# A change to a kernel

A Trainium2 kernel in raw Bass. Each change is traced through the code before it is run; then its result is given, and at the end why.

## The inputs

The reference program's inputs, by name, type and shape:

~~~text
x: float32 [8, 512, 256]
cond_256: float32 [8, 64]
L0_cond_attn_gamma_w: float32 [256, 64]
L0_cond_attn_beta_w: float32 [256, 64]
L0_cond_W_q: float32 [256, 256]
L0_cond_W_k: float32 [256, 256]
L0_cond_W_v: float32 [256, 256]
L0_cond_W_o: float32 [256, 256]
L0_cond_attn_alpha_w: float32 [256, 64]
L0_cond_ffn_gamma_w: float32 [256, 64]
L0_cond_ffn_beta_w: float32 [256, 64]
L0_cond_gate_w: float32 [1024, 256]
L0_cond_hidden_w: float32 [1024, 256]
L0_cond_out_w: float32 [256, 1024]
L0_cond_out_b: float32 [256]
L0_cond_ffn_alpha_w: float32 [256, 64]
L1_cond_weight: float32 [256]
L1_cond_bias: float32 [256]
L1_cond_lin_w: float32 [256, 64]
L1_cond_lin_b: float32 [256]
~~~

## The kernel

This version passes the check below. Parts that the changes do not touch are left out, as marked.

~~~python
from contextlib import ExitStack
import concourse.bass as bass
from concourse import mybir
F32 = mybir.dt.float32
F32R = mybir.dt.float32r
ALU = mybir.AluOpType
ACT = mybir.ActivationFunctionType
AX = mybir.AxisListType
P = 128
B = 8
T = 512
D = 256
KC = D // P
TT = T // P
NH = 16
DH = D // NH
HG = 4
NG = NH // HG
DT = 64
# ... lines 20 to 23 left out
SCALE = (NH / D) ** 0.5
UNITS = NG * TT
TAB = 3
PRO = ["COEF", "TR0", "TR1", "Q0", "K0", "Q1", "K1", "V0", "V1", "MT0"]
# ... lines 28 to 38 left out
def job_base(b, first):
    return len(PRO) if first else len(PRO) + N_FIRST - N_MID + N_MID * b
def job_no(b, first, last, op):
    return job_base(b, first) + list(jobs_of(first, last).values()).index(op)
def attention_phase(nc, dram, tensors):
    x_all, tab, coef, ident, ss2, rstd2 = (tensors[k] for k in ("x_all", "tab", "coef", "ident", "ss2", "rstd2"))
    wo_hi, wo_lo, o_raw, o_c, d_c, on_hi, on_lo, wo_t, raw = (
        tensors[k] for k in ("wo_hi", "wo_lo", "o_raw", "o_c", "d_c", "on_hi", "on_lo", "wo_t", "raw"))
    with ExitStack() as ctx:
        def sb(name, shape, dt=F32):
            return ctx.enter_context(nc.sbuf_tensor(name, shape, dt))
        def sem(name):
            return ctx.enter_context(nc.semaphore(name))
        cond = sb("cond", [DT + 1, B])
        cond_rep = sb("cond_rep", [DT + 1, B, P])
        d_s = sb("d_s", [P, 2, DS])
        w_hi = sb("w_hi", [P, KC, 3, D], F32R)
        w_lo = sb("w_lo", [P, KC, 3, D], F32R)
        ss1 = sb("ss1", [P, B * TT])
        rstd1 = sb("rstd1", [P, B * TT])
        junk = sb("junk", [P, D])
        xhat = raw[:, 0:TT * D].rearrange("p (t n) -> p t n", n=D)
        y_n = raw[:, TT * D:2 * TT * D].rearrange("p (k n) -> p k n", n=T)
        v_st = raw[:, 2 * TT * D:].rearrange("p (g t i d) -> p g t i d", g=NG, t=TT, i=HG)
        n_hi = sb("n_hi", [P, KC, T], F32R)
# ... lines 64 to 70 left out
        m_hl = sb("m_hl", [2 * HG * 2, 2, P], F32R)
# ... lines 72 to 74 left out
        ada_w = flat[0:DT + 1, 1, 0:7 * D].rearrange("p (i n) -> p i n", n=D)
        ps_s = ctx.enter_context(nc.psum_tensor("ps_s", [P, HG, T], F32))
        ps_m = ctx.enter_context(nc.psum_tensor("ps_m", [P, 2, T], F32))
        ps_o = ctx.enter_context(nc.psum_tensor("ps_o", [P, T], F32))
        ps_j = ctx.enter_context(nc.psum_tensor("ps_j", [P, T], F32))
# ... lines 80 to 95 stand in the diff
        omul_r = sem("omul_r"); ohi_r = sem("ohi_r"); olo_r = sem("olo_r")
        job_full = sem("job_full"); job_free = sem("job_free"); sp_waited = sem("sp_waited"); ffn_in = sem("ffn_in")
        ms2 = sem("ms2"); root2 = sem("root2"); rstd2_r = sem("rstd2_r")
        ow_w = sem("ow_w"); pool_waited = sem("pool_waited")
        block = ctx.enter_context(nc.Block())
        @block.sync
# ... lines 102 to 110 stand in the diff
                for i in range(2):
                    rows = stack_d[i, c].rearrange("j (r t n) -> (j r) t n", t=4, n=T)
                    sp.dma_start(rows[:, 3, :], o_raw[:, i, :]).then_inc(pad_written, 16)
            sp.wait_ge(pad_written, 64)
            def wait(semaphore, value):
                sp.wait_ge(semaphore, value)
                sp.sem_inc(sp_waited, 1)
            def stack_write(nb, c):
                for i, terms in enumerate(((qk_hi, qk_lo, qk_hi), (qk_hi, qk_hi, qk_lo))):
                    wait(qk_lo_r, 4 * nb + 2 * c + i + 1)
                    rows = stack_d[i, c].rearrange("j (r t n) -> (j r) t n", t=4, n=T)
# ... lines 122 to 124 left out
            def stack_read(nb, g, reuse):
                if reuse:
                    wait(av_done, UNITS * (nb - 1) + TT * (g + 1))
                for i, dst in enumerate((qs, ks)):
                    src = stack_d[i, g // 2, 2 * (g % 2):2 * (g % 2) + 2].rearrange("j (r n) -> r j n", n=T)
# ... lines 130 to 138 left out
            for b in range(2, B):
                sp.dma_start(x_all[:, b], dram["x"][b]).then_inc(x_in, 16)
            for g in range(NG - 1):
                v_copy(0, g)
                wait(v_in, 16 * (g + 1))
            def batch(b, first, last):
                nb = b + 1
                if not first:
                    stack_read(b, 3, True)
                    wait(stack_in, 128 * (b + 1))
                v_copy(b, 3)
                wait(v_in, 64 * (b + 1))
                if last:
                    wait(job_full, job_base(b, first))
                    gh_raw = raw[:].rearrange("p (k i n) -> p k i n", k=KC, i=2)
                    for i, name in enumerate(("gate", "hidden")):
                        sp.dma_start(gh_raw[:, :, i, :], dram[name].rearrange("(k p) n -> p k n", p=P)).then_inc(ffn_in, 16)
                    sp.wait_ge(ffn_in, 32)
                    return
                stack_write(nb, 0)
                for g in range(3):
                    if g == 2:
                        stack_write(nb, 1)
                    stack_read(nb, g, True)
                    wait(stack_in, 32 * (NG * nb + g + 1))
                    v_copy(nb, g)
                    wait(v_in, 16 * (NG * nb + g + 1))
            batch(0, True, False)
            with sp.Fori(1, B - 1) as b:
                batch(b, False, False)
# ... lines 169 to 174 stand in the diff
                pool.wait_ge(consts, n + 1)
            pool.affine_select(out=ident[:], in_=ident[:], compare_op=ALU.not_equal, fill=1.0, base=0,
                               pattern=[[-1, P]], channel_multiplier=1).then_inc(consts, 1)
            def max_rows(b, g):
# ... lines 179 to 185 stand in the diff
                        r = 64 * s + 4 * hl + 3
                        pool.dma_start(qs[r:r + 1, g].rearrange("r j n -> r (j n)").bitcast(F32),
                                       m_hl[2 * TT * s:2 * TT * (s + 1), hl, :].bitcast(F32)).then_inc(m_in, 16)
            def update_x(b, w, no):
                pool.wait_ge(job_free, no + 1)
                pool.sem_inc(pool_waited, 1)
                xs = x_all[:, bass.ds(b, 1), 2 * w:2 * w + 2, :].rearrange("p a t n -> p (a t) n")
# ... lines 193 to 202 left out
            def batch(b, first, last):
                max_rows(b, 1)
                if not first:
                    o_low(b - 1, 0)
                max_rows(b, 2)
                if not first:
                    o_norm(b - 1, 1)
                max_rows(b, 3)
                if not first:
                    o_low(b - 1, 1)
                if not first:
                    update_x(b - 1, 0, job_no(b, first, last, "WO0"))
                if not last:
                    max_rows(b + 1, 0)
                if not first:
                    update_x(b - 1, 1, job_no(b, first, last, "WO1"))
                o_norm(b, 0)
# ... lines 220 to 225 left out
        def _(act):
# ... lines 227 to 238 left out
            for i, arrived in ((0, wqk_in), (2, wvo_in)):
                act.wait_ge(arrived, 32)
                for dst, src in ((w_hi[:, :, 0:2], w_raw[:, :, 0:2]),) if i == 0 else \
                        ((w_hi[:, :, 2], w_raw[:, :, 2]), (wo_hi[:], w_raw[:, :, 3])):
                    act.activation(dst, src, ACT.Copy).then_inc(w_hi_r, 1)
            act.wait_ge(job_full, 1)
            nc.scalar.activation(coef[:], ps_j[:, 0:4 * KC * B], ACT.Copy).then_inc(job_free, 1)
# ... lines 246 to 253 stand in the diff
                act.wait_ge(job_full, no + 1)
                if reuse:
                    act.wait_ge(scr_w, 96 * (2 * (nb - 1) + i // 2 + 1))
                act.activation(qk_hi[:, i, :], ps_j[:] if reuse else ps_s[:, i], ACT.Copy).then_inc(qk_hi_r, 1)
            def v_evac(nb, w, no, reuse):
                act.wait_ge(job_full, no + 1)
                if reuse:
                    act.wait_ge(v_in, 64 * nb)
                for t in (2 * w, 2 * w + 1):
                    src = ps_j[:, D * (t % 2):D * (t % 2) + D].rearrange("p (g i d) -> p g i d", g=NG, i=HG)
# ... lines 264 to 283 left out
            def o_read(b, c, fresh):
# ... lines 285 to 291 left out
                rows = o_d[c].rearrange("g (i k d) n -> k (g i) d n", i=HG, k=2)
# ... lines 293 to 296 left out
            def rec_read(b, c):
                act.wait_ge(rec_w, 16 * (2 * b + c + 1))
                act.dma_start(d_c[:, c, :], r_d[c].rearrange("(h r n) -> h r n", r=1, n=T)
                              .broadcast_to([NH // 2, DH, T])).then_inc(rec_in, 16)
            def squares2(b, tiles):
                for t in tiles:
                    act.wait_ge(x1_r, 2 * b + 1 + t // 2)
                    if t > 0:
                        act.wait_ge(sq2, TT * b + t)
# ... lines 306 to 311 stand in the diff
                elif op[0] in "QK":
# ... lines 313 to 319 stand in the diff
                square1(n)
            act.wait_ge(ms1, 2)
            act.activation(ss1[:, TT:2 * TT], ss1[:, TT:2 * TT], ACT.Sqrt).then_inc(root1, 1)
            for k in range(TAB):
                for q in range(B // 2):
                    n = (B // 2) * k + q
# ... lines 326 to 331 stand in the diff
                for u in range(UNITS):
                    exps(b, u, not (first and u < 2))
                    if u in jobs:
                        job(b + 1, jobs[u], job_no(b, first, last, jobs[u]), True)
                    if u % TT == 0 and not (first and u == 0):
# ... lines 337 to 342 stand in the diff
                        rec_write(b - 1, 1)
                    if u == 6 and not first:
                        rec_read(b - 1, 1)
                    if u == 10:
                        o_read(b, 0, first)
                    if u == 13:
                        rec_write(b, 0)
                    if u == 14:
                        rec_read(b, 0)
                    if u == 2 and not (first or second):
                        squares2(b - 2, (2, 3))
                    if u == 15 and not first:
                        squares2(b - 1, (0, 1))
                    if first and 2 <= u < 14:
                        if u == 2:
                            act.wait_ge(x_in, 16 * (B - 2))
                        for n in (2 * (u + 2), 2 * (u + 2) + 1):
                            square1(n)
                    if last and u == 11:
                        act.wait_ge(ms2, 1)
                        act.activation(rstd2[:, 0:RT], rstd2[:, 0:RT], ACT.Sqrt).then_inc(root2, 1)
                    if first and u == 14:
                        act.wait_ge(ms1, 3)
                        act.activation(ss1[:, 2 * TT:], ss1[:, 2 * TT:], ACT.Sqrt).then_inc(root1, 1)
            batch(0, True, False)
            with act.Fori(1, 2) as b:
                batch(b, False, False, True)
            with act.Fori(2, B - 1) as b:
# ... lines 371 to 376 stand in the diff
            dve.wait_ge(sq1, TT)
            dve.tensor_scalar(ss1[:, 0:TT], ss1[:, 0:TT], EPS_RMS, None, ALU.add).then_inc(ms1, 1)
            dve.wait_ge(root1, 1)
            dve.reciprocal(rstd1[:, 0:TT], ss1[:, 0:TT]).then_inc(rstd_r, 1)
            def norm(nb, reuse):
                if reuse:
                    dve.wait_ge(y_done[0], y_done[1])
                for t in range(TT):
                    xs = x_all[:, bass.ds(nb, 1), t, :].rearrange("p a n -> p (a n)")
                    dve.tensor_scalar(xhat[:, t, :], xs, rstd1[:, bass.ds(TT * nb + t, 1)], None, ALU.mult)\
                       .then_inc(xhat_r, 1)
# ... lines 388 to 408 stand in the diff
                    dve.wait_ge(scr_w, 96 * (2 * (nb - 1) + i // 2 + 1))
                dve.tensor_tensor(qk_lo[:, i, :], ps_j[:] if reuse else ps_s[:, i], qk_hi[:, i, :].bitcast(F32), ALU.subtract)\
# ... lines 411 to 427 stand in the diff
                if reuse:
                    dve.wait_ge(x1_r, 2 * (b - 1) + w + 1)
                al = tab[:, 0, bass.ds(b, 1), :].broadcast_to([P, 2, D])
                dve.tensor_tensor(wo_t[:, w], ps_j[:].rearrange("p (t n) -> p t n", t=2), al, ALU.mult)\
                   .then_inc(job_free, 1)
# ... lines 433 to 443 stand in the diff
                if free is not None:
                    dve.wait_ge(job_full, free + 1)
# ... lines 446 to 452 stand in the diff
                qk_low(0, i, PRO.index(op), False)
            dve.wait_ge(sq1, 2 * TT)
            dve.tensor_scalar(ss1[:, TT:2 * TT], ss1[:, TT:2 * TT], EPS_RMS, None, ALU.add).then_inc(ms1, 1)
            for g in range(2):
                for qt in range(TT):
# ... lines 458 to 464 stand in the diff
            def batch(b, first, last, second):
                jobs = jobs_of(first, last)
                for u in range(UNITS):
                    g, qt = (u // TT + 2) % NG, u % TT
                    gb = b + (u // TT + 2) // NG
# ... lines 470 to 473 left out
                    if live:
                        for i in (0, 1):
                            if u // TT < 2:
                                free = job_base(b, first) - (1 if u // TT == 0 else 0)
                            else:
                                free = job_no(b, first, last, "MT2" if u // TT == 2 else "MT3")
                            reduce_max(gb, g, qt, i, free if (qt == 0 and i == 0) else None)
                    op = jobs.get(u - 1)
# ... lines 482 to 488 stand in the diff
                            wo_scale(b - 1, int(op[2]), no, not second)
                    if live:
                        for i in (2, 3):
                            reduce_max(gb, g, qt, i, None)
# ... lines 493 to 507 stand in the diff
                        dve.wait_ge(sq2, RT)
                        dve.tensor_scalar(rstd2[:, 0:RT], ss2[:].rearrange("p b t -> p (b t)")[:, 0:RT], EPS_RMS, None,
                                          ALU.add).then_inc(ms2, 1)
                    if last and u == 13:
                        dve.wait_ge(root2, 1)
                        dve.reciprocal(rstd2[:, 0:RT], rstd2[:, 0:RT]).then_inc(rstd2_r, 1)
                    if first and u == 14:
                        dve.wait_ge(sq1, B * TT)
                        dve.tensor_scalar(ss1[:, 2 * TT:], ss1[:, 2 * TT:], EPS_RMS, None, ALU.add).then_inc(ms1, 1)
                    if first and u == 15:
# ... lines 518 to 538 stand in the diff
                for k in range(KC):
                    mm = pe.matmul(ps_j[:, n * B:(n + 1) * B], ada_w[0:DT, i, k * P:(k + 1) * P], cond[0:DT, :],
                                   start=(n == 0), stop=True, skip_group_check=True)
                    n += 1
            mm.then_inc(job_full, 1)
            def transposes(nb, k, no):
                job_wait(no)
                pe.wait_ge(xhat_r, TT * (nb + 1))
                for t in range(TT):
                    mm = pe.transpose(ps_j[:, t * P:(t + 1) * P], xhat[:, t, k * P:(k + 1) * P], ident[:])
                mm.then_inc(job_full, 1)
            def split_product(out, lhs, rhs, inc=None):
                steps = [(a, c, k) for k in range(KC) for a, c in ((0, 0), (1, 0), (0, 1))]
                for n, (a, c, k) in enumerate(steps):
                    mm = pe.matmul(out, lhs(a, k), rhs(c, k), start=(n == 0), stop=(n == len(steps) - 1))
                return mm
            W, WO, N, O = (w_hi, w_lo), (wo_hi, wo_lo), (n_hi, n_lo), (on_hi, on_lo)
# ... lines 556 to 568 stand in the diff
                mm.then_inc(job_full, 1)
            def project_o(b, w, no):
                job_wait(no)
                pe.wait_ge(olo_r, 2 * (b + 1))
                for t in (2 * w, 2 * w + 1):
                    mm = split_product(ps_j[:, D * (t % 2):D * (t % 2 + 1)],
# ... lines 575 to 623 left out
            for k in range(KC):
                transposes(0, k, PRO.index(f"TR{k}"))
            pe.wait_ge(w_lo_r, 1)
            for bank, op in enumerate(("Q0", "K0", "Q1", "K1")):
                project_qk(0, op, PRO.index(op), bank)
            pe.wait_ge(w_lo_r, 3)
            for w in range(2):
                project_v(0, w, PRO.index(f"V{w}"))
            def table(n):
                k, q = n // (B // 2), n % (B // 2)
                rows = DT + (k == 2)
                if n >= HG:
                    pe.wait_ge(tab_r, n - HG + 1)
                for e in range(2):
                    mm = pe.matmul(ps_s[:, n % HG, D * e:D * (e + 1)], cond_rep[0:rows, 2 * q + e, :],
# ... lines 639 to 644 stand in the diff
                for qt in range(TT):
                    for i in range(HG):
                        max_scores(0, g, qt, i, g == 0 and qt == 0 and i < 2)
                    if HG + TT * g + qt < TAB * B // 2:
                        table(HG + TT * g + qt)
                if g == 0:
                    max_transpose(0, 0, PRO.index("MT0"))
            pe.wait_ge(tab_r, TAB * B // 2)
            def batch(b, first, last):
                jobs = jobs_of(first, last)
                for u in range(UNITS):
                    g, kb = u // TT, u % TT
                    for step in ORDER:
                        if step[0] == "S":
                            scores(b, g, kb, int(step[1]), first and u == 0)
                        elif step[0] == "M" and not (last and g >= 2):
                            max_scores(b + (g + 2) // NG, (g + 2) % NG, kb, int(step[1]), False)
                        elif step == "A" and u > 0:
                            attend(b, u - 1, first and u == 1)
                        elif step == "A" and not first:
                            attend(b - 1, UNITS - 1, False)
                        elif step == "J" and u in jobs:
                            op = jobs[u]
                            job(b if op in OWN else b - 1 if op in PREV else b + 1, op, job_no(b, first, last, op))
# ... lines 669 to 673 left out
def ffn_phase(nc, dram, tensors):
    x_all, tab, coef, ident, ss2, rstd2 = (tensors[k] for k in ("x_all", "tab", "coef", "ident", "ss2", "rstd2"))
    wo_hi, wo_lo, o_raw, o_c, d_c, on_hi, on_lo, wo_t, raw = (
        tensors[k] for k in ("wo_hi", "wo_lo", "o_raw", "o_c", "d_c", "on_hi", "on_lo", "wo_t", "raw"))
    HJ = JC // 2
    LB = B - 1
    with ExitStack() as ctx:
        def sb(name, shape, dt=F32):
            return ctx.enter_context(nc.sbuf_tensor(name, shape, dt))
        def sem(name):
            return ctx.enter_context(nc.semaphore(name))
        gh_raw = raw[:].rearrange("p (k i n) -> p k i n", k=KC, i=2)
        z = raw[:, 0:2 * TT * D].rearrange("p (u t n) -> p u t n", u=2, t=TT)
        f_t = raw[:, 2 * TT * D:3 * TT * D].rearrange("p (t n) -> p t n", t=TT)
        rows = raw[:, 3 * TT * D:].rearrange("p (i n) -> p i n", n=D)
# ... lines 689 to 695 left out
        y_n = sb("f_y_n", [P, KC, T])
        n_hi = sb("f_n_hi", [P, 2, KC, T], F32R)
# ... lines 698 to 703 left out
        mv = sb("mv", [P, TT, 2])
        sd = sb("sd", [P, TT])
        o_d = nc.dram_tensor("tail_scratch", (2, P, T), F32, kind="Internal").ap()
        ps_g = ctx.enter_context(nc.psum_tensor("ps_g", [P, 2, T], F32))
        ps_h = ctx.enter_context(nc.psum_tensor("ps_h", [P, 2, T], F32))
        ps_t = ctx.enter_context(nc.psum_tensor("ps_t", [P, KC, T], F32))
        ps_f = ctx.enter_context(nc.psum_tensor("ps_f", [P, TT, D], F32))
# ... lines 711 to 715 left out
        xhat_r = sem("f_xhat_r"); tr_full = sem("tr_full"); y_r = sem("f_y_r"); n_r = sem("f_n_r")
        gh_full = sem("gh_full"); sil_r = sem("sil_r"); act_r = sem("act_r"); a_hi_r = sem("a_hi_r")
        a_lo_r = sem("a_lo_r"); out_used = sem("out_used"); f_add = sem("f_add")
        f_mul = sem("f_mul"); x2_r = sem("x2_r"); stat_r = sem("stat_r"); sd_r = sem("sd_r"); rs_r = sem("rs_r")
# ... lines 720 to 722 left out
        def _(sp):
# ... lines 724 to 728 left out
            for k, dst in enumerate((o_c, d_c)):
                sp.dma_start(dst[:, 1, :], parts[k]).then_inc(oc_in, 16)
            sp.wait_ge(ow_in, 16)
            sp.dma_start(ow_raw[1], ow_halves[1]).then_inc(ow_in, 16)
            sp.wait_ge(gh_lo_r, JC)
# ... lines 734 to 747 stand in the diff
                cols = slice(j * P, (j + 1) * P)
                act.activation(gh_hi[:, :, :, cols], gh_raw[:, :, :, cols], ACT.Copy).then_inc(gh_hi_r, 1)
                act.wait_ge(ow_in, 16 * (j // HJ + 1))
                act.activation(ow_hi[:, j, :], ow_raw[j // HJ][:, j % HJ, :], ACT.Copy).then_inc(ow_hi_r, 1)
            split_high(0)
            def y_copy(b):
                for k in range(KC):
# ... lines 755 to 757 left out
                    cf = coef[:, :, k:k + 1, bass.ds(b, 1)].rearrange("p i k b -> p i (k b)")
# ... lines 759 to 775 left out
            def batch(b, first, last):
                for j in range(JC):
                    n = JC * b + j
                    silu(n, j, first and j < 2)
                    if j > 0:
                        high(n - 1, j - 1, first and j <= 4)
                    elif not first:
                        high(n - 1, JC - 1, False)
                    if first and j + 2 < JC:
                        split_high(j + 2)
                    if j == 4 and not last:
                        y_copy(b + 1)
                    if isinstance(b, int) and b == 1 and j in (1, 2):
                        for t in (2 * j - 2, 2 * j - 1):
                            act.wait_ge(x1_r, j)
                            if t > 0:
                                act.wait_ge(sq2, t)
                            act.activation(junk, x_all[:, LB, t, :], ACT.Square, scale=1.0 / DH,
                                           accum_out=ss2[:, LB, t:t + 1]).then_inc(sq2, 1)
                    if j == 5 and not first:
                        deviation(b - 1)
                        if isinstance(b, int) and b == 1:
                            act.wait_ge(ms2, 1)
                            act.activation(rstd2[:, RT:], rstd2[:, RT:], ACT.Sqrt).then_inc(root2, 1)
# ... lines 800 to 807 left out
        def _(dve):
# ... lines 809 to 825 left out
            def split_n(b, par, fresh):
                for k in range(KC):
                    dve.wait_ge(y_r, KC * b + k + 1)
                    if not fresh:
                        dve.wait_ge(gh_full, 2 * JC * (b - 1))
                    dve.tensor_copy(n_hi[:, par, k, :], y_n[:, k, :]).then_inc(n_r, 1)
                    dve.wait_ge(n_r, 4 * b + 2 * k + 1)
                    dve.tensor_tensor(n_lo[:, par, k, :], y_n[:, k, :], n_hi[:, par, k, :].bitcast(F32), ALU.subtract)\
                       .then_inc(n_r, 1)
# ... lines 835 to 848 left out
            def add_bias(b, fresh):
                dve.wait_ge(out_used, JC * (b + 1))
                if not fresh:
                    dve.wait_ge(x2_r, 2 * b)
# ... lines 853 to 860 stand in the diff
                for t in range(TT):
                    dve.wait_ge(x2_r, 2 * b + t // 2 + 1)
                    xs = x_all[:, bass.ds(b, 1), t, :].rearrange("p a n -> p (a n)")
                    dve.bn_stats(st[:, t, :], xs).then_inc(stat_r, 1)
                for t in range(TT):
                    dve.wait_ge(stat_r, 9 * b + t + 1)
# ... lines 867 to 889 stand in the diff
                        dve.wait_ge(oc_in, 32)
                    part = d_c[:, 1, q * P:(q + 1) * P]
                    dve.reciprocal(part, part).then_inc(on_r, 1)
                if j == 3:
                    dve.wait_ge(on_r, 4)
                    dve.tensor_tensor(o_c[:, 1, :], o_c[:, 1, :], d_c[:, 1, :], ALU.mult).then_inc(on_r, 1)
# ... lines 896 to 906 left out
            def first_pair():
                for b in (0, 1):
                    for j in range(JC):
# ... lines 910 to 925 left out
                        if j == 4 and b == 1:
                            stats(0)
                            dve.wait_ge(sq2, TT)
                            dve.tensor_scalar(rstd2[:, RT:], ss2[:].rearrange("p b t -> p (b t)")[:, RT:], EPS_RMS,
# ... lines 930 to 937 stand in the diff
            def next_batch(b, par, fresh, last):
                for j in range(JC):
# ... lines 940 to 944 left out
                    if j == 1 and not last:
                        norm(b + 1, False)
                    if j == 4:
# ... lines 948 to 955 stand in the diff
                next_batch(2 * i + 1, 1, False, False)
            with dve.Fori(2, B // 2 - 1) as i:
                next_batch(2 * i, 0, False, False)
                next_batch(2 * i + 1, 1, False, False)
            next_batch(B - 2, 0, False, False)
# ... lines 961 to 968 stand in the diff
                for w in range(2):
                    pool.wait_ge(f_add, 2 * b + w + 1)
                    pool.sem_inc(mul_begun, 1)
                    t = f_t[:, 2 * w:2 * w + 2]
                    pool.tensor_tensor(t, t, tab[:, 1, bass.ds(b, 1), :].broadcast_to([P, 2, D]), ALU.mult)\
                        .then_inc(f_mul, 1)
            for w in range(2):
                pool.wait_ge(wo_used, w + 1)
                xs = x_all[:, LB, 2 * w:2 * w + 2, :]
                pool.tensor_tensor(xs, xs, wo_t[:, w], ALU.add).then_inc(x1_r, 1)
            pool.wait_ge(rows_in, 48)
            shift = tab[:, 2]
            wrow, brow = (rows[:, i:i + 1, :].broadcast_to([P, B, D]) for i in (1, 3))
# ... lines 982 to 988 stand in the diff
            GH, N, OW, A = (gh_hi, gh_lo), (n_hi, n_lo), (ow_hi, ow_lo), (a_hi, a_lo)
            PARTS = ((0, 0), (1, 0), (0, 1))
            def transposes(b, fresh):
                pe.wait_ge(xhat_r, TT * (b + 1))
                if isinstance(b, int) and b == 2:
                    pe.wait_ge(wo_used, 2)
                for k in range(KC):
                    if not fresh:
                        pe.wait_ge(y_r, KC * (b - 1) + k + 1)
                    for t in range(TT):
                        mm = pe.transpose(ps_t[:, k, t * P:(t + 1) * P], xhat[:, t, k * P:(k + 1) * P], ident[:])
# ... lines 1000 to 1039 left out
            def batch(b, par, first, last):
                for j in range(JC):
                    n = JC * b + j
                    n_batch[0] = b
                    if first:
                        pe.wait_ge(gh_lo_r, j + 1)
                    gate_hidden(n, par, j, first and j < 2)
                    if j >= LAG:
                        if first:
                            pe.wait_ge(ow_lo_r, j - LAG + 1)
                        project_out(n - LAG, j - LAG, b, first)
                    elif not first:
                        project_out(n - LAG, j - LAG + JC, b - 1, False)
                    if j == 3 and not last:
                        transposes(b + 1, False)
                    if first and j in (5, 6):
                        project_o(j - 5)
# ... lines 1057 to 1065 left out
def build(nc, dram):
    with ExitStack() as ctx:
        def sb(name, shape, dt=F32):
            return ctx.enter_context(nc.sbuf_tensor(name, shape, dt))
        tensors = {
            "x_all": sb("x_all", [P, B, TT, D]),
            "tab": sb("tab", [P, TAB, B, D]),
# ... lines 1073 to 1079 left out
            "o_c": sb("o_c", [P, 2, T]),
            "d_c": sb("d_c", [P, 2, T]),
            "on_hi": sb("on_hi", [P, 2, T], F32R),
# ... lines 1083 to 1105 left out
    dram = {k[3:]: nc.dram_tensor(k, a.shape, mybir.dt.from_np(a.dtype), kind="ExternalInput").ap()
            for k, a in arrays.items()}
# ... lines 1108 to 1111 left out
~~~

## The check

Each version is built for the chip and then run in the instruction-level simulator with its race detector on. The run must end, and the outputs must be finite and agree with the reference within bounds. A version can fail by a data race, a semaphore race, a deadlock, NaN or inf, wrong values, a read of memory that it has not written, or a refusal by the build. The simulator fills memory that was never written with NaN and refuses most reads of bytes that still belong to an earlier tile.

## Change 1, to the kernel above

~~~diff
--- before.py
+++ after.py
@@ -80,16 +80,16 @@
         stack_d = nc.dram_tensor("stack_scratch", (2, 2, HG, P * T), F32, kind="Internal").ap()
         o_d = nc.dram_tensor("out_scratch", (2, 2, P, T), F32, kind="Internal").ap()
         r_d = nc.dram_tensor("reciprocal_scratch", (2, P * DS), F32, kind="Internal").ap()
-        x0_in = sem("x0_in"); x1_in = sem("x1_in"); x_in = sem("x_in"); small_in = sem("small_in")
+        x0_in = sem("x0_in"); x1_in = sem("x1_in"); x_in = sem("x_in"); small_in = sem("small_in"); table_w_in = sem("table_w_in")
         wqk_in = sem("wqk_in"); wvo_in = sem("wvo_in")
         consts = sem("consts"); rep_ready = sem("rep_ready"); pad_written = sem("pad_written")
         w_hi_r = sem("w_hi_r"); w_lo_r = sem("w_lo_r")
         sq1 = sem("sq1"); ms1 = sem("ms1"); root1 = sem("root1"); rstd_r = sem("rstd_r")
         coef_r = sem("coef_r"); tab_full = sem("tab_full"); tab_r = sem("tab_r")
-        xhat_r = sem("xhat_r"); y_r = sem("y_r"); n_r = sem("n_r")
+        xhat_r = sem("xhat_r"); n_hi_r = sem("n_hi_r"); n_lo_r = sem("n_lo_r")
         qk_hi_r = sem("qk_hi_r"); qk_lo_r = sem("qk_lo_r"); v_r = sem("v_r")
         scr_w = sem("scr_w"); stack_in = sem("stack_in"); v_in = sem("v_in")
-        mx_full = sem("mx_full"); mx_red = sem("mx_red"); m_r = sem("m_r"); m_in = sem("m_in")
+        mx_full = sem("mx_full"); mx_red = sem("mx_red"); m_hi_r = sem("m_hi_r"); m_lo_r = sem("m_lo_r"); m_in = sem("m_in")
         s_full = sem("s_full"); p_r = sem("p_r"); av_done = sem("av_done")
         o_r = sem("o_r"); oc_in = sem("oc_in"); x1_r = sem("x1_r"); sq2 = sem("sq2")
         den_in = sem("den_in"); rec_r = sem("rec_r"); rec_w = sem("rec_w"); rec_in = sem("rec_in")
@@ -102,9 +102,8 @@
         def _(sp):
             sp.dma_start(x_all[:, 0], dram["x"][0]).then_inc(x0_in, 16)
             sp.dma_start(cond[0:DT, :], dram["cond"]).then_inc(small_in, 16)
-            for i, name in enumerate(("gamma1", "beta1", "gamma2", "beta2", "alpha1", "alpha2", "lin_w")):
+            for i, name in enumerate(("gamma1", "beta1", "gamma2", "beta2")):
                 sp.dma_start(ada_w[0:DT, i, :], dram[name]).then_inc(small_in, 16)
-            sp.dma_start(ada_w[DT:DT + 1, 6, :], dram["lin_b"].rearrange("(a n) -> a n", a=1)).then_inc(small_in, 16)
             sp.dma_start(x_all[:, 1], dram["x"][1]).then_inc(x1_in, 16)
             sp.wait_ge(consts, 5)
             for c in range(2):
@@ -169,6 +168,9 @@
             batch(B - 1, False, True)
         @block.gpsimd
         def _(pool):
+            for i, name in ((4, "alpha1"), (5, "alpha2"), (6, "lin_w")):
+                pool.dma_start(ada_w[0:DT, i, :], dram[name]).then_inc(table_w_in, 16)
+            pool.dma_start(ada_w[DT:DT + 1, 6, :], dram["lin_b"].rearrange("(a n) -> a n", a=1)).then_inc(table_w_in, 16)
             for n, (ap, value) in enumerate(((ident[:], 0.0), (cond[DT:DT + 1, :], 1.0), (o_raw[:, 0, :], 0.0),
                                              (o_raw[:, 1, :], 1.0), (v_st[:, :, :, :, DH:32], 1.0))):
                 pool.memset(ap, value).then_inc(consts, 1)
@@ -179,7 +181,7 @@
                 n = NG * b + g
                 if not (isinstance(n, int) and n == 0):
                     pool.wait_ge(m_in, 64 * n)
-                pool.wait_ge(m_r, 2 * (n + 1))
+                pool.wait_ge(m_lo_r, n + 1)
                 pool.sem_inc(pool_waited, 1)
                 for s in range(2):
                     for hl in range(2):
@@ -246,8 +248,9 @@
             def y_copy(nb, k, no, reuse):
                 act.wait_ge(job_full, no + 1)
                 if reuse:
-                    act.wait_ge(n_r, 4 * nb)
+                    act.wait_ge(n_lo_r, 2 * nb)
                 cf = coef[:, :, k:k + 1, bass.ds(nb, 1)].rearrange("p i k b -> p i (k b)")
+                act.activation(n_hi[:, k, :], ps_j[:], ACT.Identity, scale=cf[:, 0], bias=cf[:, 1]).then_inc(n_hi_r, 1)
                 act.activation(y_n[:, k, :], ps_j[:], ACT.Identity, scale=cf[:, 0], bias=cf[:, 1])\
                    .then_inc(job_free, 1)
             def qk_copy(nb, i, no, reuse):
@@ -306,6 +309,15 @@
                     col = ss2[:, bass.ds(b, 1), t:t + 1].rearrange("p a b -> p (a b)")
                     act.activation(junk[:], x_all[:, bass.ds(b, 1), t, :].rearrange("p a n -> p (a n)"), ACT.Square,
                                    scale=1.0 / DH, accum_out=col).then_inc(sq2, 1)
+            def max_high(b, g, no):
+                n = NG * b + g
+                act.wait_ge(job_full, no + 1)
+                if not (isinstance(n, int) and n == 0):
+                    act.wait_ge(m_in, 64 * n)
+                act.activation(m_hl[:, 0, :], ps_j[0:2 * HG * 2, 0:P], ACT.Copy, scale=-1.0).then_inc(m_hi_r, 1)
+            def o_high(b, c):
+                act.wait_ge(omul_r, 2 * b + c + 1)
+                act.activation(on_hi[:, c, :], o_c[:, c, :], ACT.Copy).then_inc(ohi_r, 1)
             def job(nb, op, no, reuse):
                 if op in ("TR0", "TR1"):
                     y_copy(nb, int(op[2]), no, reuse)
@@ -313,7 +325,9 @@
                     qk_copy(nb, 2 * int(op[1]) + "QK".index(op[0]), no, reuse)
                 elif op[0] == "V":
                     v_evac(nb, int(op[1]), no, reuse)
-            for no, op in enumerate(PRO):
+                elif op[0:2] == "MT":
+                    max_high(nb - (op != "MT0"), int(op[2]), no)
+            for no, op in enumerate(PRO[:-1]):
                 job(0, op, no, False)
             act.wait_ge(x1_in, 16)
             for n in range(TT, 2 * TT):
@@ -326,6 +340,7 @@
                     act.wait_ge(tab_full, n + 1)
                     act.activation(tab[:, k, 2 * q:2 * q + 2, :], ps_s[:, n % HG, :],
                                    ACT.Tanh if k == 2 else ACT.Copy).then_inc(tab_r, 1)
+            max_high(0, 0, PRO.index("MT0"))
             act.wait_ge(pad_written, 64)
             def batch(b, first, last, second=False):
                 jobs = jobs_of(first, last)
@@ -337,6 +352,10 @@
                         o_evac(b - (u == 0), (u // TT - 1) % NG, not (first and u < 12))
                     if u % TT == 1 and not (first and u == 1) and not (last and u == 13):
                         o_write(b - (u == 1), (u // TT - 1) % NG)
+                    if u in (1, 9) and not first:
+                        if not second:
+                            act.wait_ge(job_full, job_no(b - 1, False, False, "WO1") + 1)
+                        o_high(b - 1, u // 8)
                     if u == 2 and not first:
                         o_read(b - 1, 1, second)
                     if u == 5 and not first:
@@ -371,6 +390,8 @@
                 batch(b, False, False)
             batch(B - 1, False, True)
             o_evac(B - 1, 3, True)
+            act.wait_ge(job_full, job_no(B - 1, False, True, "WO1") + 1)
+            o_high(B - 1, 0)
             squares2(B - 2, (2, 3))
         @block.vector
         def _(dve):
@@ -388,21 +409,18 @@
             y_done = [None, None]
             dve.wait_ge(rstd_r, 1)
             norm(0, False)
-            dve.wait_ge(small_in, 16 * 9)
+            dve.wait_ge(small_in, 16 * 5)
             dve.wait_ge(consts, 2)
             dve.tensor_copy(cond_rep[:], cond[:].unsqueeze(2).broadcast_to([DT + 1, B, P])).then_inc(rep_ready, 1)
             def w_low(n, low, high, src):
                 dve.wait_ge(w_hi_r, n)
                 dve.tensor_tensor(low, src, high.bitcast(F32), ALU.subtract).then_inc(w_lo_r, 1)
             w_low(1, w_lo[:, :, 0:2], w_hi[:, :, 0:2], w_raw[:, :, 0:2])
-            def split_n(nb, k, no, last_read):
+            def n_low(nb, k, no):
+                dve.wait_ge(n_hi_r, 2 * nb + k + 1)
                 dve.wait_ge(job_free, no + 1)
-                if last_read is not None:
-                    dve.wait_ge(job_full, last_read + 1)
-                dve.tensor_copy(n_hi[:, k, :], y_n[:, k, :]).then_inc(n_r, 1)
-                dve.wait_ge(n_r, 4 * nb + 2 * k + 1)
                 dve.tensor_tensor(n_lo[:, k, :], y_n[:, k, :], n_hi[:, k, :].bitcast(F32), ALU.subtract)\
-                   .then_inc(n_r, 1)
+                   .then_inc(n_lo_r, 1)
             def qk_low(nb, i, no, reuse):
                 dve.wait_ge(qk_hi_r, 4 * nb + i + 1)
                 if reuse:
@@ -411,17 +429,13 @@
                    .then_inc(qk_lo_r, 1)
                 dve.wait_ge(qk_lo_r, 4 * nb + i + 1)
                 dve.sem_inc(job_free, 1)
-            def max_parts(b, g, no):
+            def max_low(b, g, no):
                 n = NG * b + g
-                src = ps_j[0:2 * HG * 2, 0:P]
-                dve.wait_ge(job_full, no + 1)
-                if not (isinstance(n, int) and n == 0):
-                    dve.wait_ge(m_in, 64 * n)
-                dve.tensor_scalar(m_hl[:, 0, :], src, -1.0, None, ALU.mult).then_inc(m_r, 1)
-                dve.wait_ge(m_r, 2 * n + 1)
-                dve.scalar_tensor_tensor(out=m_hl[:, 1, :], in0=src, scalar=-1.0, in1=m_hl[:, 0, :].bitcast(F32),
-                                         op0=ALU.mult, op1=ALU.subtract).then_inc(m_r, 1)
-                dve.wait_ge(m_r, 2 * n + 2)
+                dve.wait_ge(m_hi_r, n + 1)
+                dve.scalar_tensor_tensor(out=m_hl[:, 1, :], in0=ps_j[0:2 * HG * 2, 0:P], scalar=-1.0,
+                                         in1=m_hl[:, 0, :].bitcast(F32), op0=ALU.mult, op1=ALU.subtract)\
+                   .then_inc(m_lo_r, 1)
+                dve.wait_ge(m_lo_r, n + 1)
                 dve.sem_inc(job_free, 1)
             def wo_scale(b, w, no, reuse):
                 dve.wait_ge(job_full, no + 1)
@@ -433,11 +447,6 @@
             def o_recip(b, c):
                 dve.wait_ge(den_in, 16 * (2 * b + c + 1))
                 dve.reciprocal(d_s[:, c, :], d_s[:, c, :]).then_inc(rec_r, 1)
-            def o_high(b, c, last_read):
-                if last_read is not None:
-                    dve.wait_ge(job_full, last_read + 1)
-                dve.wait_ge(omul_r, 2 * b + c + 1)
-                dve.tensor_copy(on_hi[:, c, :], o_c[:, c, :]).then_inc(ohi_r, 1)
             def reduce_max(b, g, qt, i, free):
                 n = UNITS * HG // NG * (NG * b + g) + HG * qt + i
                 dve.wait_ge(mx_full, n + 1)
@@ -446,7 +455,7 @@
                 dve.tensor_reduce(mx[:, g % 2, i % 2, i // 2, qt:qt + 1], ps_m[:, i % 2, :], AX.X, ALU.max)\
                    .then_inc(mx_red, 1)
             for k in range(2):
-                split_n(0, k, PRO.index(f"TR{k}"), None)
+                n_low(0, k, PRO.index(f"TR{k}"))
             w_low(2, w_lo[:, :, 2], w_hi[:, :, 2], w_raw[:, :, 2])
             w_low(3, wo_lo[:], wo_hi[:], w_raw[:, :, 3])
             for i, op in enumerate(("Q0", "K0", "Q1", "K1")):
@@ -458,7 +467,7 @@
                     for i in range(HG):
                         reduce_max(0, g, qt, i, None)
                 if g == 0:
-                    max_parts(0, 0, PRO.index("MT0"))
+                    max_low(0, 0, PRO.index("MT0"))
                     dve.wait_ge(root1, 2)
                     dve.reciprocal(rstd1[:, TT:2 * TT], ss1[:, TT:2 * TT]).then_inc(rstd_r, 1)
             dve.wait_ge(rstd_r, 2)
@@ -482,7 +491,7 @@
                     if u > 0 and op is not None:
                         no = job_no(b, first, last, op)
                         if op in ("TR0", "TR1"):
-                            split_n(b + 1, int(op[2]), no, job_base(b, first) - 1)
+                            n_low(b + 1, int(op[2]), no)
                         elif op[0] in "QK":
                             qk_low(b + 1, 2 * int(op[1]) + "QK".index(op[0]), no, True)
                         elif op in PREV:
@@ -493,15 +502,9 @@
                     op = jobs.get(u)
                     if op is not None and op[0:2] == "MT":
                         g_m = int(op[2])
-                        max_parts(b + (g_m == 0), g_m, job_no(b, first, last, op))
-                    if not first:
-                        before = None if second else job_no_prev(b)
-                        if u == 1:
-                            o_high(b - 1, 0, before)
-                        if u == 4:
-                            o_recip(b - 1, 1)
-                        if u == 9:
-                            o_high(b - 1, 1, before)
+                        max_low(b + (g_m == 0), g_m, job_no(b, first, last, op))
+                    if u == 4 and not first:
+                        o_recip(b - 1, 1)
                     if u == 12:
                         o_recip(b, 0)
                     if last and u == 10:
@@ -518,21 +521,18 @@
                         dve.wait_ge(root1, 3)
                         dve.reciprocal(rstd1[:, 2 * TT:], ss1[:, 2 * TT:]).then_inc(rstd_r, 1)
                         dve.wait_ge(rstd_r, 3)
-            def job_no_prev(b):
-                return job_no(b - 1, False, False, "WO1")
             batch(0, True, False, False)
             with dve.Fori(1, 2) as b:
                 batch(b, False, False, True)
             with dve.Fori(2, B - 1) as b:
                 batch(b, False, False, False)
             batch(B - 1, False, True, False)
-            o_high(B - 1, 0, job_no(B - 1, False, True, "WO1"))
         @block.tensor
         def _(pe):
             def job_wait(no):
                 if not (isinstance(no, int) and no == 0):
                     pe.wait_ge(job_free, no)
-            pe.wait_ge(small_in, 16 * 9)
+            pe.wait_ge(small_in, 16 * 5)
             pe.wait_ge(consts, 6)
             n = 0
             for i in range(4):
@@ -556,13 +556,13 @@
             def project_qk(nb, op, no, bank=None):
                 if bank is None:
                     job_wait(no)
-                pe.wait_ge(n_r, 4 * (nb + 1))
+                pe.wait_ge(n_lo_r, 2 * (nb + 1))
                 i, c = "QK".index(op[0]), int(op[1])
                 split_product(ps_j[:] if bank is None else ps_s[:, bank], lambda a, k: W[a][:, k, i, c * P:(c + 1) * P], lambda a, k: N[a][:, k, :])\
                     .then_inc(job_full, 1)
             def project_v(nb, w, no):
                 job_wait(no)
-                pe.wait_ge(n_r, 4 * (nb + 1))
+                pe.wait_ge(n_lo_r, 2 * (nb + 1))
                 for t in (2 * w, 2 * w + 1):
                     mm = split_product(ps_j[:, D * (t % 2):D * (t % 2 + 1)],
                                        lambda a, k: N[a][:, k, t * P:(t + 1) * P], lambda a, k: W[a][:, k, 2, :])
@@ -639,6 +639,7 @@
                                    ada_w[0:rows, 4 + k, :], start=True, stop=True)
                 mm.then_inc(tab_full, 1)
             pe.wait_ge(rep_ready, 1)
+            pe.wait_ge(table_w_in, 64)
             for n in range(HG):
                 table(n)
             for g in range(2):
@@ -734,14 +735,19 @@
             for i, name in ((0, "out_b"), (1, "l1_w"), (3, "l1_b")):
                 sp.dma_start(rows[:, i, :], dram[name].partition_broadcast(P)).then_inc(rows_in, 16)
             def batch(b, par):
-                sp.wait_ge(z_r, 6 * (b + 1))
+                sp.wait_ge(z_r, 2 * TT * (b + 1))
                 sp.sem_inc(sp_waited, 1)
                 sp.dma_start(dram["out"][bass.ds(b, 1)].rearrange("a p t n -> p (a t) n"), z[:, par]).then_inc(stored, 16)
                 sp.wait_ge(stored, 16 * (b + 1))
                 sp.sem_inc(sp_waited, 1)
-            with sp.Fori(0, B // 2) as i:
+            with sp.Fori(0, B // 2 - 1) as i:
                 batch(2 * i, 0)
                 batch(2 * i + 1, 1)
+            batch(B - 2, 0)
+            for w in range(2):
+                sp.wait_ge(z_r, 2 * TT * B - 2 + 2 * w)
+                sp.dma_start(dram["out"][B - 1][:, 2 * w:2 * w + 2, :], z[:, 1, 2 * w:2 * w + 2]).then_inc(stored, 16)
+            sp.wait_ge(stored, 16 * (B + 1))
         @block.scalar
         def _(act):
             def split_high(j):
@@ -853,8 +859,14 @@
                 for w in range(2):
                     dve.tensor_tensor(f_t[:, 2 * w:2 * w + 2], ps_f[:, 2 * w:2 * w + 2],
                                       rows[:, 0:1, :].broadcast_to([P, 2, D]), ALU.add).then_inc(f_add, 1)
-            def stats(b):
+            def x_tile(b, t):
+                return x_all[:, bass.ds(b, 1), t, :].rearrange("p a n -> p (a n)")
+            def stats(b, last=False):
                 for w in range(2):
+                    if last:
+                        dve.wait_ge(f_add, 2 * b + w + 1)
+                        al = tab[:, 1, b:b + 1, :].broadcast_to([P, 2, D])
+                        dve.tensor_tensor(f_t[:, 2 * w:2 * w + 2], f_t[:, 2 * w:2 * w + 2], al, ALU.mult).then_inc(f_mul, 1)
                     dve.wait_ge(f_mul, 2 * b + w + 1)
                     xs = x_all[:, bass.ds(b, 1), 2 * w:2 * w + 2, :].rearrange("p a t n -> p (a t) n")
                     dve.tensor_tensor(xs, xs, f_t[:, 2 * w:2 * w + 2], ALU.add).then_inc(x2_r, 1)
@@ -867,23 +879,23 @@
                     dve.bn_aggr(mv[:, t, :], st[:, t, :]).then_inc(stat_r, 1)
                 dve.wait_ge(stat_r, 9 * b + 8)
                 dve.tensor_scalar(sd[:], mv[:, :, 1], EPS_LN, None, ALU.add).then_inc(stat_r, 1)
-            def layer_norm(b, par, fresh):
+            def centre(b, par, fresh):
+                if not fresh:
+                    dve.wait_ge(stored, 16 * (b - 1))
+                for t in range(TT):
+                    dve.scalar_tensor_tensor(out=z[:, par, t, :], in0=x_tile(b, t), scalar=mv[:, t, 0:1],
+                                             in1=rows[:, 2, :], op0=ALU.subtract, op1=ALU.mult).then_inc(z_r, 1)
+            def layer_norm(b, par):
                 dve.wait_ge(sd_r, b + 1)
                 dve.reciprocal(sd[:], sd[:]).then_inc(rs_r, 1)
                 dve.wait_ge(rs_r, b + 1)
-                if not fresh:
-                    dve.wait_ge(stored, 16 * (b - 1))
-                for t in range(TT):
-                    xs = x_all[:, bass.ds(b, 1), t, :].rearrange("p a n -> p (a n)")
-                    dve.tensor_scalar(z[:, par, t, :], xs, mv[:, t, 0:1], sd[:, t:t + 1], ALU.subtract, ALU.mult)\
-                       .then_inc(z_r, 1)
-                dve.wait_ge(z_r, 6 * b + 4)
-                zz = z[:, par]
-                dve.tensor_tensor(zz, zz, rows[:, 2:3, :].broadcast_to([P, TT, D]), ALU.mult).then_inc(z_r, 1)
-                dve.wait_ge(z_r, 6 * b + 5)
                 if not (isinstance(b, int) and b > 0):
                     dve.wait_ge(shift_r, 3)
-                dve.tensor_tensor(zz, zz, tab[:, 2, bass.ds(b, 1), :].broadcast_to([P, TT, D]), ALU.add).then_inc(z_r, 1)
+                shift = tab[:, 2, bass.ds(b, 1), :].rearrange("p a n -> p (a n)")
+                for t in range(TT):
+                    dve.wait_ge(z_r, 2 * TT * b + max(t + 1, TT))
+                    dve.scalar_tensor_tensor(out=z[:, par, t, :], in0=z[:, par, t, :], scalar=sd[:, t:t + 1], in1=shift,
+                                             op0=ALU.mult, op1=ALU.add).then_inc(z_r, 1)
             def attention_tail(j):
                 for q in {1: (0, 1), 2: (2, 3)}.get(j, ()):
                     if q == 0:
@@ -930,8 +942,10 @@
                                               None, ALU.add).then_inc(ms2, 1)
                         if j == 5:
                             split_n(b + 1, 1 - b, b == 0)
+                        if j == 5 and b == 1:
+                            centre(0, 0, True)
                         if j == 6 and b == 1:
-                            layer_norm(0, 0, True)
+                            layer_norm(0, 0)
                             dve.wait_ge(root2, 1)
                             dve.reciprocal(rstd2[:, RT:], rstd2[:, RT:]).then_inc(rstd2_r, 1)
                             dve.wait_ge(rstd2_r, 1)
@@ -948,8 +962,10 @@
                         stats(b - 1)
                     if j == 5 and not last:
                         split_n(b + 1, 1 - par, False)
+                    if j == 5:
+                        centre(b - 1, 1 - par, fresh)
                     if j == 6:
-                        layer_norm(b - 1, 1 - par, fresh)
+                        layer_norm(b - 1, 1 - par)
             first_pair()
             with dve.Fori(1, 2) as i:
                 next_batch(2 * i, 0, True, False)
@@ -961,8 +977,9 @@
             next_batch(B - 1, 1, False, True)
             low(JC * B - 1, JC - 1, False)
             add_bias(B - 1, False)
-            stats(B - 1)
-            layer_norm(B - 1, 1, False)
+            stats(B - 1, True)
+            centre(B - 1, 1, False)
+            layer_norm(B - 1, 1)
         @block.gpsimd
         def _(pool):
             def batch(b):
@@ -982,7 +999,7 @@
             for n, (row, op) in enumerate(((brow, ALU.add), (wrow, ALU.mult), (brow, ALU.add))):
                 pool.tensor_tensor(shift, shift, row, op).then_inc(shift_r, 1)
                 pool.wait_ge(shift_r, n + 1)
-            with pool.Fori(0, B) as b:
+            with pool.Fori(0, B - 1) as b:
                 batch(b)
         @block.tensor
         def _(pe):
~~~

### Trace

1. Hunks in order.
 - Semaphores: `table_w_in`, `n_hi_r`/`n_lo_r`, `m_hi_r`/`m_lo_r` replace `n_r`, `m_r` and `y_r`.
 - SP/Pool: alpha1, alpha2, lin_w, lin_b move to the Pool queue. `small_in` waits drop from 9 to 5.
 - ACT: `y_copy` also writes `n_hi`. `max_high` writes `m_hl[:, 0]` and `o_high` writes `on_hi`. The call for MT0 follows the table loop.
 - DVE: `split_n` becomes `n_low`, `max_parts` becomes `max_low`; `o_high` leaves.
 - PE: `n_lo_r` waits, and a `table_w_in` wait.
 - FFN: `z_r` goes from 6 to `2 * TT` per batch, `centre`/`layer_norm` use fused operations, the last batch's alpha multiply goes to DVE, and the last store is split in two.

2. Loads. SP now sends cond plus four weights on `small_in`: 5 x 16 = 80, equal to both waits `16 * 5`. Pool sends three weights plus lin_b: 4 x 16 = 64, equal to `pe.wait_ge(table_w_in, 64)`, which stands before `table(0)`. The coefficient matmuls read only `i` in 0..3, all under `small_in`. Each wait is for the full sum, so the partial DMA increments do no harm. This closes.

3. `n_hi`. Does ACT overwrite it while PE still reads it? The removed DVE wait was `job_full` at `last_read + 1` with `last_read = job_base - 1`. `y_copy` waits `job_full` at `no + 1`, with `no` at least `job_base`, which is stronger since PE jobs finish in order. The previous `n_low` is covered by `n_lo_r >= 2 * nb`. `n_low` then waits `n_hi_r >= 2 * nb + k + 1` and `job_free >= no + 1`, so both operands have landed. PE waits `n_lo_r >= 2 * (nb + 1)`. Closed.

4. `m_hl` in steady state. ACT waits `m_in >= 64 * n`, which is four DMAs for each earlier n. DVE waits `m_hi_r >= n + 1`, and Pool waits `m_lo_r >= n + 1`. `job_free` is raised by DVE only after `m_lo_r`, when both reads of `ps_j` are over. `nb - (op != "MT0")` with nb = b + 1 gives b + 1 for MT0 and b for the others, matching DVE's `b + (g_m == 0)`. Bytes and counts agree.

5. Prologue placement of MT0. Question: can ACT reach `max_high(0, 0, ...)` when DVE needs it? ACT's program there is `for k in range(TAB): for q in range(B // 2):` with `act.wait_ge(tab_full, n + 1)`, n = 0..11, and only then `max_high`, which stands at the outer indentation. So `m_hi_r` first becomes 1 after `tab_full` has reached 12.

6. PE's side. Tables 0..3 come first. For g = 0, each qt issues four `max_scores` and then `table(HG + TT * g + qt)`, tables 4..7. Then `max_transpose(0, 0, ...)` fills MT0. For g = 1, qt = 0, four `max_scores` come before `table(8)`. So tables 8..11, and with them `tab_full` 9..12, lie behind the score matmuls of group 1.

7. What those matmuls need. `ps_m` is `[P, 2, T]`: two banks of 512 fp32, and `reduce_max` reads `ps_m[:, i % 2, :]`. The index is n = 16 * g + 4 * qt + i. Group 1's i = 0 and 1 are n = 16 and 17; i = 2 is n = 18 and takes bank 0 again, so it must follow the reduction of n = 16. The body of `max_scores` is left out, but its last argument, `g == 0 and qt == 0 and i < 2`, exempts just the first two scores. A matmul into bank 0 without the wait would overwrite scores not yet reduced, and the Trainium skill's page "PSUM — Partial Sum Buffer" says that hardware does not arbitrate such accesses.

8. DVE's side. Its prologue loop runs sixteen `reduce_max(0, 0, qt, i, None)`, n = 0..15, and then, under `if g == 0:`, `max_low(0, 0, ...)`. Its first wait is `dve.wait_ge(m_hi_r, n + 1)`, so `m_hi_r >= 1`. Group 1's reductions, n = 16 onward, come later on the same queue.

9. Running it: after group 0, `mx_red` = 16 and `tab_full` can be 8. PE does MT0's transpose, then scores n = 16 and 17, and stops at n = 18, waiting for the reduction of n = 16. DVE stands at `m_hi_r >= 1`. ACT has evacuated tables 0..7 and stands at `tab_full >= 9`. PE would raise that only in `table(8)`, behind score 18. ACT waits on PE, PE on DVE, DVE on ACT.

10. Can anything break the ring? `m_hi_r` has one incrementer, `max_high`; `tab_full` is raised in `table` alone; `mx_red` in `reduce_max` alone. Pool and SP raise none of these. In the old code DVE's `max_parts` waited on `job_full` from PE's transpose, not on ACT, so group 1 could proceed and table 8 followed. The ring is new, and no timing avoids it, because each engine's queue keeps program order.

11. Remaining places, briefly. `o_high(b - 1, u // 8)` at u = 1 and 9 gives c = 0 and 1, and keeps the WO1 wait in all but the second batch. FFN: eight `z_r` increments per batch; `layer_norm` waits `8b + 4` for t = 0..3 through `max(t + 1, TT)`, covering all centre writes. The final store waits 62 and 64 of 64, so tiles 0..1 are finished at 62. `stored` totals 16 * 9 = 144, as waited. `f_mul` for the last batch comes from DVE, and Pool stops at B - 1. These close.

12. Weighing: the ring in steps 5 to 9 is certain on every schedule and lies in the prologue, before any output is written. The forecast is a hang in the first batch's setup, with ACT at `tab_full`, PE at group 1's third score matmul and DVE in `max_low`.

Verdict before the run: it deadlocks (chance of passing: 3 in 100).

### Result

The version deadlocked.

~~~text
DeadlockException: Deadlock detected!
simulate(): machine quiescent with 46 timeline(s) still parked — deadlock:
  core 0 I-132: parked on SemWait { wait: SyncWait { sync_type: semaphore, id: 123, ant_name: Some("qk_lo_r"), wait_mode: sem_ge_imm, wait_value: Some(5), wait_reg: None }, receive_overhead_ns: 0 }
  core 0 I-1789: parked on SemWait { wait: SyncWait { sync_type: semaphore, id: 130, ant_name: Some("m_hi_r"), wait_mode: sem_ge_imm, wait_value: Some(1), wait_reg: None }, receive_overhead_ns: 7 }
  core 0 I-2893: parked on SemWait { wait: SyncWait { sync_type: semaphore, id: 129, ant_name: Some("mx_red"), wait_mode: sem_ge_imm, wait_value: Some(17), wait_reg: None }, receive_overhead_ns: 29 }
~~~

## Trying a fix

Steps 5 to 9 of the trace found this ring. I-1789, parked on `m_hi_r` at 1, is DVE in `max_low`; I-2893, parked on `mx_red` at 17, is PE before score 18. `qk_lo_r` at 5 is SP waiting downstream. ACT must call MT0's `max_high` right after evacuating table 7.

~~~diff
--- before.py
+++ after.py
@@ -341,5 +341,6 @@
                     act.activation(tab[:, k, 2 * q:2 * q + 2, :], ps_s[:, n % HG, :],
                                    ACT.Tanh if k == 2 else ACT.Copy).then_inc(tab_r, 1)
-            max_high(0, 0, PRO.index("MT0"))
+                    if n == HG + TT - 1:
+                        max_high(0, 0, PRO.index("MT0"))
             act.wait_ge(pad_written, 64)
             def batch(b, first, last, second=False):
~~~

PE issues tables 0 to 7 and MT0's transpose before any score of group 1, so ACT's wait at `job_full` 10 needs nothing from table 8. `max_high` then frees DVE, its reductions free score 18, and tables 8 to 11 follow. No count changes. The remaining risk is a fault that the early hang hid, in the left-out job schedule around `o_high` and `max_high` or in the rewritten second phase; the printed counts there agree. Chance of passing: 82 in 100.

The patched version passed the check.

The passing run confirms that `max_high` after table 7 opens the ring and that no second fault lay behind it under this check; the patched version was not run on a chip. The patch cures the fault and gives up no printed part of the change: ACT still makes the high part. The "must" before the patch is too strict: by the printed lines a call right after table 4, 5 or 6 would open the ring as well, since what matters is that it stands before ACT's wait for table 8 and needs nothing that comes behind it. Another place to mend is PE's queue, with tables 8 to 11 issued before group 1's scores; no run tested any of these.

## Why change 1 failed

An unmet wait holds back the engine's later work: the Trainium skill's page "PSUM — Partial Sum Buffer" says that the ScalarE and VectorE queues are strict FIFO and that matmuls start in program order. Before change 1, DVE's `max_parts` waited on `job_full` from PE's transpose and had no wait on ACT of its own. The same waits would hang a chip too, though no chip run was made.

The trace in hindsight. Steps 5 to 9 decided it, and they hold. Step 7 inferred the wait inside the left-out body of `max_scores` from its last argument; the message confirms it. Step 10's claim of single incrementers covers printed lines only, and the result agrees. ACT's stop at `tab_full` 9 is still inferred, since its line is not printed, but the patched version, which moves only ACT's call, passes.

To carry over. When a step moves to another engine's queue, list every wait that precedes it there, and check that none depends on work that the step's own consumer releases only behind its wait for the step.
